# A change to a kernel

A Trainium2 kernel in raw Bass. Each change is traced through the code before it is run; then its result is given, and at the end why.

## The inputs

From the reference program:

~~~python
kernel_name = 'mk_dlrm_tower_d1_rec_r8_f6beb6'
~~~

The reference program's inputs, by name, type and shape:

~~~text
dense_ctx: float32 [2048, 16]
ids: int32 [2048, 40]
tbl_0: float32 [1250, 32]
tbl_1: float32 [1250, 32]
tbl_2: float32 [1000, 32]
tbl_3: float32 [1000, 32]
tbl_4: float32 [125000, 32]
tbl_5: float32 [125000, 32]
tbl_6: float32 [1250, 32]
tbl_7: float32 [12500, 32]
tbl_8: float32 [12500, 32]
tbl_9: float32 [125000, 32]
tbl_10: float32 [1000, 32]
tbl_11: float32 [1000, 32]
tbl_12: float32 [125000, 32]
tbl_13: float32 [1250, 32]
tbl_14: float32 [1000, 32]
tbl_15: float32 [1250, 32]
tbl_16: float32 [12500, 32]
tbl_17: float32 [1000, 32]
tbl_18: float32 [1250, 32]
tbl_19: float32 [1000, 32]
tbl_20: float32 [12500, 32]
tbl_21: float32 [1000, 32]
tbl_22: float32 [12500, 32]
tbl_23: float32 [1250, 32]
tbl_24: float32 [1000, 32]
tbl_25: float32 [12500, 32]
tbl_26: float32 [12500, 32]
tbl_27: float32 [1000, 32]
tbl_28: float32 [125000, 32]
tbl_29: float32 [12500, 32]
tbl_30: float32 [1000, 32]
tbl_31: float32 [1000, 32]
tbl_32: float32 [12500, 32]
tbl_33: float32 [12500, 32]
tbl_34: float32 [1000, 32]
tbl_35: float32 [1000, 32]
tbl_36: float32 [1250, 32]
tbl_37: float32 [125000, 32]
tbl_38: float32 [12500, 32]
tbl_39: float32 [12500, 32]
W_top1: float32 [32, 512]
b_top1: float32 [512]
W_top2: float32 [512, 256]
b_top2: float32 [256]
W_top3: float32 [256, 1]
L0_rec_W: float32 [780, 32, 32]
L0_rec_dense_w: float32 [780, 16]
L0_rec_dense_b: float32 [16]
L0_rec_gamma: float32 [16]
L0_rec_beta: float32 [16]
~~~

## The kernel

This version passes the check below. Lines that stand in the diff are not repeated here, as marked.

~~~python
import concourse.bass as bass
from concourse import mybir
from contextlib import ExitStack
F32 = mybir.dt.float32
F32R = mybir.dt.float32r
I32 = mybir.dt.int32
ALU = mybir.AluOpType
ACT = mybir.ActivationFunctionType
P = 128
# ... lines 10 to 86 stand in the diff
    H1, H2 = w2.shape
    M1, M2 = H1 // P, H2 // P
    C = w1.shape[0]
    assert BLOCKS >= 4 and BLOCKS % 2 == 0 and M1 == 4 and M2 == 2
    with ExitStack() as ctx:
        def sb(name, shape, dt=F32):
            return ctx.enter_context(nc.sbuf_tensor(name, shape, dt))
# ... lines 94 to 119 stand in the diff
        a2 = a1[:, 0:M2, :]
        y_sb = sb("y_sb", [1, BS])
# ... lines 122 to 133 stand in the diff
        dense_in = sem("dense_in")
        params_in = sem("params_in")
        ids_in = [sem(f"ids_in{s}") for s in range(2)]
        context_in = [sem(f"context_in{s}") for s in range(2)]
        gathered = [sem(f"gathered{g}") for g in range(GROUPS)]
        high_weights = sem("high_weights")
        low_weights = sem("low_weights")
        constants = sem("constants")
# ... lines 142 to 162 stand in the diff
                self.k, self.half, self.parity, self.first, self.last = k, half, parity, first, last
            def before(self):
                return Step(self.k - 1, self.half - (1 - self.parity), 1 - self.parity)
            def after(self):
                return Step(self.k + 1, self.half + self.parity, 1 - self.parity)
        def each_block(engine, emit):
            emit(Step(0, 0, 0, first=True))
            with engine.Fori(0, BLOCKS // 2 - 1) as i:
                emit(Step(2 * i + 1, i, 1))
                emit(Step(2 * i + 2, i + 1, 0))
            emit(Step(BLOCKS - 1, BLOCKS // 2 - 1, 1, last=True))
        ACT_STEPS = 9
        NORM_STEPS = 3
        @block.sync
        def _(sp):
            for piece in range(PIECES):
                s = piece % STAGES
                if piece >= STAGES:
                    sp.wait_ge(high_weights, piece - STAGES + 1)
                    sp.wait_ge(low_weights, piece - STAGES + 1)
                for copy in range(2):
                    sp.dma_start(staging[s][copy * E:(copy + 1) * E, :],
                                 w_units[:, piece * PIECE:(piece + 1) * PIECE]).then_inc(weights_in[s], 16)
        @block.gpsimd
        def _(pool):
            pool.memset(identity[:], 0.0).then_inc(constants, 1)
# ... lines 189 to 237 stand in the diff
                act.dma_start(ids_sb[:, b.parity, :, :],
                              ids[bass.ds(b.k * BS, BS), :].rearrange("(t p) f -> p t f", p=P)
                              ).then_inc(ids_in[b.parity], 16)
            def load_context(b):
                act.dma_start(z_cat[D:C, b.parity, :], ctx_t[:, bass.ds(b.k * BS, BS)]
# ... lines 243 to 255 stand in the diff
            act.dma_start(b1_sb[:, :], b1).then_inc(params_in, 16)
            act.dma_start(b2_sb[:, :], b2).then_inc(params_in, 16)
            def split_high(b, g):
                act.wait_ge(gathered[g], BT * GROUP * 16 * (b.k + 1))
                if not b.first or g >= XS_RING:
# ... lines 261 to 274 stand in the diff
                        last = act.activation(slot[half * 64:(half + 1) * 64, :, odd, :],
# ... lines 276 to 293 stand in the diff
                    act.activation(sq_sb[:, :], mlp_ps[0:D, 0, :], ACT.Square).then_inc(mlp_act, 1)
                    act.activation(hc_sb[:, :], mlp_ps[0:D, 0, :], ACT.Copy).then_inc(mlp_act, 1)
                elif stage == "variance":
                    act.activation(std_sb[:, :], mlp_ps[0:D, 0, :], ACT.Sqrt, bias=eps_sb[:, :]
                                   ).then_inc(mlp_act, 1)
                elif stage in ("up_low", "up_high"):
                    for m in range(2):
                        c = 2 * (stage == "up_high") + m
                        act.activation(a1[:, c, :], mlp_ps[:, m, :], ACT.Relu, bias=b1_sb[:, c:c + 1]
                                       ).then_inc(mlp_act, 1)
                elif stage == "middle_3":
                    for m in range(2):
                        last = act.activation(a2[:, m, :], mlp_ps[:, m, :], ACT.Relu,
                                              bias=b2_sb[:, m:m + 1])
                    last.then_inc(mlp_act, 1)
                elif stage == "out":
                    act.activation(y_sb[:, :], mlp_ps[0:1, 0, :], ACT.Copy).then_inc(mlp_act, 1)
                    act.wait_ge(mlp_act, done + ACT_STEPS)
                    act.dma_start(out[bass.ds(b.k * BS, BS), :].rearrange("b o -> o b"), y_sb[:, :]
# ... lines 313 to 360 stand in the diff
                dve.wait_ge(high_weights, piece + 1)
# ... lines 362 to 404 stand in the diff
                dve.wait_ge(normed, NORM_STEPS * b.k + 1)
                dve.tensor_tensor(rstd_sb[:, :], hc_sb[:, :], rstd_sb[:, :], ALU.mult).then_inc(normed, 1)
                dve.wait_ge(normed, NORM_STEPS * b.k + 2)
                dve.tensor_scalar(z_cat[0:D, b.parity, :], rstd_sb[:, :], gamma_sb[:, :], beta_sb[:, :],
# ... lines 409 to 428 stand in the diff
                if not b.first or g >= 1:
                    pe.wait_ge(movers_ready, seq)
                for pair in range(2):
                    for t in range(BT):
                        last = pe.matmul(
                            mover_ps[:, pair, t * P:(t + 1) * P],
                            x_split[:, g % XS_RING, t, 2 * pair:2 * pair + 2, :, :].rearrange("p f h e -> p (f h e)"),
                            identity_r[:, :], start=True, stop=True)
# ... lines 437 to 485 stand in the diff
                if stage == "center":
                    pe.wait_ge(h_copied, b.k + 1)
                elif stage == "variance":
                    pe.wait_ge(mlp_act, done + 2)
            def mlp(b, stage):
                done = ACT_STEPS * b.k
                if stage == "center":
                    last = pe.matmul(mlp_ps[0:D, 0, :], centering[:, :], h_sb[:, :], start=True, stop=True)
                elif stage == "variance":
                    last = pe.matmul(mlp_ps[0:D, 0, :], averaging[:, :], sq_sb[:, :], start=True, stop=True)
                elif stage in ("up_low", "up_high"):
                    if stage == "up_low":
                        pe.wait_ge(mlp_act, done + 3)
                        pe.wait_ge(normed, NORM_STEPS * (b.k + 1))
                        pe.wait_ge(context_in[b.parity], 16 * (b.half + 1))
                    else:
                        pe.wait_ge(mlp_act, done + 5)
                    for m in range(2):
                        c = 2 * (stage == "up_high") + m
                        last = pe.matmul(mlp_ps[:, m, :], w1_sb[:, c * P:(c + 1) * P], z_cat[:, b.parity, :],
                                         start=True, stop=True)
                elif stage != "out":
                    quarter = int(stage[-1])
                    if quarter == 0:
                        pe.wait_ge(mlp_act, done + 7)
                    m = quarter // 2
                    for c in range(quarter % 2 * 2, quarter % 2 * 2 + 2):
                        last = pe.matmul(mlp_ps[:, m, :], w2_sb[:, c, m * P:(m + 1) * P], a1[:, c, :],
                                         start=(c == 0), stop=(c == M1 - 1))
                else:
                    pe.wait_ge(mlp_act, done + 8)
                    for c in range(M2):
# ... lines 518 to 552 stand in the diff
    import numpy as np
    pair = {}
    for i in range(FIELDS):
# ... lines 556 to 577 stand in the diff
def kernel(**inputs):
# ... lines 579 to 590 stand in the diff
    arrays = {name: np.ascontiguousarray(a) for name, a in arrays.items()}
    nc = bacc.Bacc("TRN2", target_bir_lowering=False, num_devices=1)
    aps = {name: nc.dram_tensor(f"in_{name}", a.shape, mybir.dt.from_np(a.dtype), kind="ExternalInput").ap()
           for name, a in arrays.items()}
    out = nc.dram_tensor("out", (arrays["ids"].shape[0], 1), F32, kind="ExternalOutput").ap()
    tables = [aps.pop(f"tbl_{f}") for f in range(FIELDS)]
    interaction_tower(nc, tables=tables, out=out, **aps)
    result = run_bass_kernel_spmd(nc, [{f"in_{name}": a for name, a in arrays.items()}], core_ids=[0])
    return result.results[0]["out"]
~~~

## The check

Each version is built for the chip and then run in the instruction-level simulator with its race detector on. The run must end, and the outputs must be finite and agree with the reference within bounds. A version can fail by a data race, a semaphore race, a deadlock, NaN or inf, wrong values, a read of memory that it has not written, or a refusal by the build. The simulator fills memory that was never written with NaN and refuses most reads of bytes that still belong to an earlier tile.

## Change 1, to the kernel above

~~~diff
--- before.py
+++ after.py
@@ -10,77 +10,54 @@
 FIELDS = 40
 E = 32
 GROUP = 4
-OCTET = 8
 GROUPS = FIELDS // GROUP
-OCTETS = FIELDS // OCTET
 D = 16
+QUADS = 4
 LN_EPS = 1e-3
 BS = 256
 BT = BS // P
-def units_of(j):
-    octet, r = divmod(j, OCTET)
-    own = [] if r == 0 else [("S", octet)] if r <= GROUP else [("D", octet)]
-    return [("D", o) for o in range(octet)] + own
-SIZE = {"S": 1, "D": 2}
 def plan():
-    tiles, left = [], []
-    for j in range(FIELDS):
-        work = units_of(j)
-        while len(work) >= 2:
-            tiles.append([(j, *w) for w in work[:2]])
-            work = work[2:]
-        if work and left and left[0][1:] != (*work[0],):
-            tiles.append(left)
-            left = []
-        left += [(j, *w) for w in work]
-        full = 2 if j < GROUP + 1 or left and left[0][1] == "D" else 4
-        if left and (len(left) == full or j in (OCTET - 1, OCTET)):
-            tiles.append(left)
-            left = []
-    return tiles + [left] * bool(left)
+    tiles = []
+    for g in range(GROUPS):
+        left = []
+        for j in range(GROUP * g, GROUP * (g + 1)):
+            n = g + (j > GROUP * g)
+            tiles += [[(j, w, TILE_UNITS)] for w in range(0, n - n % TILE_UNITS, TILE_UNITS)]
+            if n % TILE_UNITS:
+                seg = (j, n - n % TILE_UNITS, n % TILE_UNITS)
+                if left and (left[-1][1:] != seg[1:] or (len(left) + 1) * seg[2] > TILE_UNITS):
+                    tiles.append(left)
+                    left = []
+                left = left + [seg]
+        tiles += [left] * bool(left)
+    return tiles
+TILE_UNITS = 4
 TILES = plan()
 NT = len(TILES)
-TILE_UNITS = 4
 RING = 3
-assert NT % 2 == 1 and NT % RING == 0
-STEP_OF = [max(seg[0] for seg in tile) for tile in TILES]
-assert STEP_OF == sorted(STEP_OF)
-TILES_BEFORE = [sum(t < j for t in STEP_OF) for j in range(FIELDS + 1)]
-GROUP_USED = [1 + max(i for i, tile in enumerate(TILES) if any(seg[0] // GROUP == g for seg in tile))
-              for g in range(GROUPS)]
-DIRECT_FROM, DIRECT_EVERY = 28, 8
-def doubles_in(i):
-    return sum(kind == "D" for _, kind, _ in TILES[i])
-def is_added(i):
-    return doubles_in(i) > 0 and not (i >= DIRECT_FROM and i % DIRECT_EVERY == 0)
-SUMS_BEFORE = [sum(is_added(i) for i in range(n)) for n in range(NT + 1)]
-NSUM = SUMS_BEFORE[NT]
-SEGMENTS = [seg for tile in TILES for seg in tile]
-UNIT_AT, SEGMENT_AT = {}, {}
-for seg in SEGMENTS:
-    UNIT_AT[seg] = sum(SIZE[other[1]] for other in SEGMENT_AT)
-    SEGMENT_AT[seg] = len(SEGMENT_AT)
-UNITS = sum(SIZE[seg[1]] for seg in SEGMENTS)
-SINGLE_AT = {seg: n for n, seg in enumerate(seg for seg in SEGMENTS if seg[1] == "S")}
-DOUBLE_AT = {seg: n for n, seg in enumerate(seg for seg in SEGMENTS if seg[1] == "D")}
-SINGLES, DOUBLES = len(SINGLE_AT), len(DOUBLE_AT)
-WINDOW_UNITS = 3 * OCTETS
-def window_at(kind, octet):
-    return 3 * octet + (kind == "D")
+assert NT % 2 == 0 and NT % RING == 0
+TILES_BEFORE = [sum(tile[0][0] < GROUP * g for tile in TILES) for g in range(GROUPS + 1)]
+GROUP_OF = [tile[0][0] // GROUP for tile in TILES]
+UNITS_IN = [sum(seg[2] for seg in tile) for tile in TILES]
+UNITS_BEFORE = [sum(UNITS_IN[:i]) for i in range(NT + 1)]
+UNITS = UNITS_BEFORE[NT]
 PIECES = 21
 PIECE = UNITS // PIECES * P
 assert UNITS % PIECES == 0
-FRONT_AT = [38, 0, 5] + [GROUP * g - 3 for g in range(3, GROUPS)]
-SPLIT_FIRST = {3: 8, 4: 12, 5: 16, 6: 20, 7: 24, 8: 28, 9: 31}
-SPLIT_FIRST_NEXT = {0: 35, 1: 37, 2: 38, 3: 39}
-SPLIT = {4: 3, 5: 10, 6: 16, 7: 21, 8: 25, 9: 29}
-SPLIT_NEXT = {0: 30, 1: 33, 2: 35, 3: 37}
-MLP_AT = {24: "center", 25: "variance", 27: "up_low", 28: "up_high", 29: "middle_0", 30: "middle_1",
-          31: "middle_2", 32: "middle_3", 34: "out"}
-MLP_NORM_AT = 26
-MLP_STAGES = len(MLP_AT)
+CONTRACT_LAG = 3
+def inside(g, share):
+    return TILES_BEFORE[g] + int(share * (TILES_BEFORE[g + 1] - TILES_BEFORE[g] - 1))
+SPLIT_AFTER = {inside(g, 0.3): (g + 1) % GROUPS for g in range(GROUPS)}
+FRONT_AFTER = {inside(g, 0.6): (g + 1) % GROUPS for g in range(GROUPS)}
+FIRST_SPLIT_PIECE = 6
+COPY_H_AFTER = CONTRACT_LAG - 1
+MLP_AFTER = {20: "center", 23: "variance", 28: "up_low", 30: "up_high", 33: "middle_0", 34: "middle_1",
+             36: "middle_2", 37: "middle_3", 41: "out"}
+MLP_NORM_AFTER = 25
+STORED_AFTER = 55
+MLP_STAGES = len(MLP_AFTER)
 XS_RING = 5
-def interaction_tower(nc, ids, tables, w_units, dw_doubles, dw_singles, dense_b, gamma, beta, ctx_t,
+def interaction_tower(nc, ids, tables, w_units, dw, dense_b, gamma, beta, ctx_t,
                       w1, b1, w2, b2, w3, out):
     B = ids.shape[0]
     BLOCKS = B // BS
@@ -94,26 +71,25 @@
         def sem(name):
             return ctx.enter_context(nc.semaphore(name))
         w_split = sb("w_split", [P, UNITS * P], F32R)
-        dwd = sb("dwd", [P, DOUBLES, D])
-        dws = sb("dws", [P, SINGLES, D])
-        windows = sb("windows", [P, 2, WINDOW_UNITS, BS])
+        dw_sb = sb("dw_sb", [P, UNITS, D])
+        windows = sb("windows", [P, 2, GROUPS, BS])
         movers = sb("movers", [P, 2, GROUP, BS], F32R)
-        x_nat = sb("x_nat", [P, OCTETS, BT, OCTET * E])
+        x_nat = sb("x_nat", [P, GROUPS, BT, GROUP * E])
         x_split = sb("x_split", [P, XS_RING, BT, GROUP, 2, E], F32R)
         products = sb("products", [P, RING, TILE_UNITS, BS])
-        sums = sb("sums", [P, RING, 2, BS])
         ids_sb = sb("ids_sb", [P, 2, BT, FIELDS], I32)
         identity = sb("identity", [P, P])
         identity_r = sb("identity_r", [P, P], F32R)
-        centering = sb("centering", [D, D])
+        centering = sb("centering", [P, D])
         averaging = sb("averaging", [D, D])
-        db_sb, gamma_sb, beta_sb = sb("db_sb", [D, 1]), sb("gamma_sb", [D, 1]), sb("beta_sb", [D, 1])
+        db_sb, gamma_sb, beta_sb = sb("db_sb", [P, 1]), sb("gamma_sb", [D, 1]), sb("beta_sb", [D, 1])
         w1_sb = sb("w1_sb", [C, H1])
         w2_sb = sb("w2_sb", [P, M1, H2])
         w3_sb = sb("w3_sb", [P, M2])
         b1_sb, b2_sb = sb("b1_sb", [P, M1]), sb("b2_sb", [P, M2])
-        h_sb, hc_sb, sq_sb = sb("h_sb", [D, BS]), sb("hc_sb", [D, BS]), sb("sq_sb", [D, BS])
-        std_sb, rstd_sb = h_sb, sq_sb
+        h_sb = sb("h_sb", [P, BS])
+        hc_sb, sq_sb, std_sb = sb("hc_sb", [D, BS]), sb("sq_sb", [D, BS]), sb("std_sb", [D, BS])
+        rstd_sb = sq_sb
         eps_sb = sb("eps_sb", [D, 1])
         z_cat = sb("z_cat", [C, 2, BS])
         a1 = sb("a1", [P, M1, BS])
@@ -122,12 +98,12 @@
         flats = [windows[0:64, 1, :, :].rearrange("p u b -> p (u b)"),
                  products[0:64, :, :, :].rearrange("p r u b -> p (r u b)")]
         staging = [flat[:, s * PIECE:(s + 1) * PIECE]
-                   for flat, size in zip(flats, (WINDOW_UNITS * BS, RING * TILE_UNITS * BS))
+                   for flat, size in zip(flats, (GROUPS * BS, RING * TILE_UNITS * BS))
                    for s in range(size // PIECE)]
         STAGES = len(staging)
         t_ps = ctx.enter_context(nc.psum_tensor("t_ps", [P, 2, TILE_UNITS, BS], F32))
         mover_ps = ctx.enter_context(nc.psum_tensor("mover_ps", [P, 2, BS], F32))
-        window_ps = ctx.enter_context(nc.psum_tensor("window_ps", [P, 2, BS], F32))
+        window_ps = ctx.enter_context(nc.psum_tensor("window_ps", [P, 2 * BS], F32))
         h_ps = ctx.enter_context(nc.psum_tensor("h_ps", [P, 2 * BS], F32))
         mlp_ps = ctx.enter_context(nc.psum_tensor("mlp_ps", [P, 2, BS], F32))
         weights_in = [sem(f"weights_in{s}") for s in range(len(staging))]
@@ -142,21 +118,19 @@
         identity_rounded = sem("identity_rounded")
         high_split = sem("high_split")
         low_split = sem("low_split")
+        h_cleared = sem("h_cleared")
         movers_transposed = sem("movers_transposed")
         windows_transposed = sem("windows_transposed")
         movers_ready = sem("movers_ready")
         windows_ready = sem("windows_ready")
         t_ready = sem("t_ready")
         multiplied = sem("multiplied")
-        added = sem("added")
         contracted = sem("contracted")
         h_copied = sem("h_copied")
         mlp_mm = sem("mlp_mm")
         mlp_act = sem("mlp_act")
         normed = sem("normed")
         out_done = sem("out_done")
-        def rows_of(g):
-            return x_nat[:, g // 2, :, g % 2 * GROUP * E:(g % 2 + 1) * GROUP * E]
         block = ctx.enter_context(nc.Block())
         class Step:
             def __init__(self, k, half, parity, first=False, last=False):
@@ -189,49 +163,37 @@
             pool.memset(centering[:], -1.0 / D).then_inc(constants, 1)
             pool.memset(averaging[:], 1.0 / D).then_inc(constants, 1)
             pool.memset(eps_sb[:], LN_EPS).then_inc(constants, 1)
-            pool.wait_ge(constants, 4)
-            pool.affine_select(out=identity[:], in_=identity[:], compare_op=ALU.not_equal, fill=1.0, base=0,
-                               pattern=[[-1, P]], channel_multiplier=1).then_inc(constants, 1)
-            pool.affine_select(out=centering[:], in_=centering[:], compare_op=ALU.not_equal,
-                               fill=1.0 - 1.0 / D, base=0, pattern=[[-1, D]], channel_multiplier=1
-                               ).then_inc(constants, 1)
-            def wait_for_slot(b, g):
+            waits_carrier = pool.alloc_register("waits_carrier")
+            pool.reg_mov(waits_carrier, 0)
+            def finish_constants():
+                pool.wait_ge(constants, 4)
+                pool.affine_select(out=identity[:], in_=identity[:], compare_op=ALU.not_equal, fill=1.0,
+                                   base=0, pattern=[[-1, P]], channel_multiplier=1).then_inc(constants, 1)
+                for q in range(QUADS):
+                    pool.affine_select(out=centering[:], in_=centering[:], compare_op=ALU.not_equal,
+                                       fill=1.0 - 1.0 / D, base=-32 * q, pattern=[[-1, D]],
+                                       channel_multiplier=1).then_inc(constants, 1)
+                    pool.wait_ge(constants, 6 + q)
+            def gather(b, g):
                 if g == 0:
                     pool.wait_ge(ids_in[b.parity], 16 * (b.half + 1))
                 if not b.first:
-                    pool.wait_ge(high_split, GROUPS * (b.k - 1) + g + 1)
                     pool.wait_ge(low_split, GROUPS * (b.k - 1) + g + 1)
-                    pool.wait_ge(windows_transposed, GROUPS * (b.k - 1) + (g | 1) + 1)
-            def gather(b, g):
+                    pool.wait_ge(windows_transposed, GROUPS * (b.k - 1) + g + 1)
+                    pool.reg_add(waits_carrier, waits_carrier, 1)
                 for t in range(BT):
                     for f in range(GROUP):
                         field = GROUP * g + f
                         pool.indirect_dma_start(
-                            rows_of(g)[:, t, f * E:(f + 1) * E], None, tables[field][:, :],
+                            x_nat[:, g, t, f * E:(f + 1) * E], None, tables[field][:, :],
                             bass.IndirectOffsetOnAxis(ap=ids_sb[:, b.parity, t, field:field + 1], axis=0)
                         ).then_inc(gathered[g], 16)
-            def split_low(b, g):
-                seq = GROUPS * b.k + g
-                pool.wait_ge(gathered[g], BT * GROUP * 16 * (b.k + 1))
-                pool.wait_ge(high_split, seq + 1)
-                xs = x_split[:, g % XS_RING, :, :, :, :]
-                pool.tensor_tensor(xs[:, :, :, 1, :],
-                                   rows_of(g).rearrange("p t (f e) -> p t f e", e=E),
-                                   xs[:, :, :, 0, :].bitcast(F32),
-                                   ALU.subtract).then_inc(low_split, 1)
-            LAG = 2
             def emit(b):
                 for g in range(GROUPS):
-                    wait_for_slot(b, g)
-                    if g >= LAG:
-                        split_low(b, g - LAG)
-                    elif not b.first:
-                        split_low(b.before(), g - LAG + GROUPS)
                     gather(b, g)
+                    if b.first and g == 0:
+                        finish_constants()
             each_block(pool, emit)
-            final = Step(BLOCKS - 1, BLOCKS // 2 - 1, 1)
-            for g in range(GROUPS - LAG, GROUPS):
-                split_low(final, g)
         @block.scalar
         def _(act):
             def load_ids(b):
@@ -243,13 +205,12 @@
                               ).then_inc(context_in[b.parity], 16)
             load_ids(Step(0, 0, 0))
             for dst, src in ((db_sb, dense_b), (gamma_sb, gamma), (beta_sb, beta)):
-                act.dma_start(dst[:, :], src.rearrange("(d o) -> d o", o=1)).then_inc(params_in, 16)
-            for s in range(OCTET):
-                act.dma_start(dwd[s * D:(s + 1) * D, :, :],
-                              dw_doubles[s:s + 1, :, :].broadcast_to([D, DOUBLES, D])).then_inc(dense_in, 16)
+                if dst is db_sb:
+                    act.wait_ge(h_cleared, 2)
+                act.dma_start(dst[0:D, :], src.rearrange("(d o) -> d o", o=1)).then_inc(params_in, 16)
             for s in range(GROUP):
-                act.dma_start(dws[s * E:(s + 1) * E, :, :],
-                              dw_singles[s:s + 1, :, :].broadcast_to([E, SINGLES, D])).then_inc(dense_in, 16)
+                act.dma_start(dw_sb[s * E:(s + 1) * E, :, :], dw[s:s + 1, :, :].broadcast_to([E, UNITS, D])
+                              ).then_inc(dense_in, 16)
             act.dma_start(w1_sb[:, :], w1).then_inc(params_in, 16)
             act.dma_start(w2_sb[:, :, :], w2.rearrange("(m p) n -> p m n", p=P)).then_inc(params_in, 16)
             act.dma_start(w3_sb[:, :], w3).then_inc(params_in, 16)
@@ -261,14 +222,14 @@
                     act.wait_ge(movers_transposed, GROUPS * b.k + g - XS_RING + 1)
                 xs = x_split[:, g % XS_RING, :, :, :, :]
                 act.activation(xs[:, :, :, 0, :],
-                               rows_of(g).rearrange("p t (f e) -> p t f e", e=E),
+                               x_nat[:, g, :, :].rearrange("p t (f e) -> p t f e", e=E),
                                ACT.Copy).then_inc(high_split, 1)
             def evacuate(b, g):
                 seq = GROUPS * b.k + g
                 act.wait_ge(movers_transposed, seq + 1)
                 if not b.first or g >= 2:
                     behind = b if g >= 2 else b.before()
-                    act.wait_ge(t_ready, NT * behind.k + GROUP_USED[(g - 2) % GROUPS])
+                    act.wait_ge(t_ready, NT * behind.k + TILES_BEFORE[(g - 2) % GROUPS + 1])
                 slot = movers[:, g % 2, :, :].rearrange("p (a c) b -> p a c b", c=2)
                 for odd in range(2):
                     for half in range(2):
@@ -276,18 +237,11 @@
                                               mover_ps[odd * 64:(odd + 1) * 64, :, :], ACT.Copy)
                 last.then_inc(movers_ready, 1)
                 act.wait_ge(windows_transposed, seq + 1)
-                octet = g // 2
                 if g == 0 and not b.first:
                     act.wait_ge(multiplied, NT * (b.k - 1) + 1)
-                if g % 2 == 0:
-                    act.activation(windows[:, b.parity, window_at("S", octet), :], window_ps[:, 0, :], ACT.Copy
-                                   ).then_inc(windows_ready, 1)
-                else:
-                    at = window_at("D", octet)
-                    act.activation(windows[:, b.parity, at:at + 2, :], window_ps[:, :, :],
-                                   ACT.Copy).then_inc(windows_ready, 1)
+                act.activation(windows[:, b.parity, g, :], window_ps[:, 0:BS], ACT.Copy).then_inc(windows_ready, 1)
             def mlp(b, stage):
-                stage_no = list(MLP_AT.values()).index(stage)
+                stage_no = list(MLP_AFTER.values()).index(stage)
                 act.wait_ge(mlp_mm, MLP_STAGES * b.k + stage_no + 1)
                 done = ACT_STEPS * b.k
                 if stage == "center":
@@ -313,48 +267,49 @@
                                   ).then_inc(out_done, 16)
             def copy_h(b):
                 act.wait_ge(contracted, NT * (b.k + 1))
-                act.activation(h_sb[:, :], h_ps[32 * b.parity:32 * b.parity + D, 0:BS], ACT.Identity,
+                act.activation(h_sb[:, :], h_ps[:, 0:BS], ACT.Identity,
                                bias=db_sb[:, :]).then_inc(h_copied, 1)
-            act.wait_ge(constants, 6)
+            act.wait_ge(constants, 9)
             act.activation(identity_r[:, :], identity[:, :], ACT.Copy).then_inc(identity_rounded, 1)
-            split_at_piece = {5: 0, 11: 1, 18: 2}
             for piece in range(PIECES):
                 s = piece % STAGES
                 act.wait_ge(weights_in[s], 32 * (piece // STAGES + 1))
                 act.activation(w_split[0:64, piece * PIECE:(piece + 1) * PIECE], staging[s][:, :], ACT.Copy
                                ).then_inc(high_weights, 1)
-                if piece in split_at_piece:
-                    split_high(Step(0, 0, 0, first=True), split_at_piece[piece])
+                if piece == FIRST_SPLIT_PIECE:
+                    split_high(Step(0, 0, 0, first=True), 0)
             evacuate(Step(0, 0, 0, first=True), 0)
             act.wait_ge(params_in, 8 * 16)
             def emit(b):
                 if not b.last:
                     load_ids(b.after())
                 load_context(b)
-                for j in range(FIELDS):
-                    if j == 6 and not b.first:
+                for i in range(NT):
+                    if i == COPY_H_AFTER and not b.first:
                         copy_h(b.before())
-                    if j == 39 and not b.first:
+                    if i in MLP_AFTER and not b.first:
+                        mlp(b.before(), MLP_AFTER[i])
+                    if i == STORED_AFTER and not b.first:
                         act.wait_ge(out_done, 16 * b.k)
-                    if j in MLP_AT and not b.first:
-                        mlp(b.before(), MLP_AT[j])
-                    for g in range(GROUPS):
-                        if (SPLIT_FIRST if b.first else SPLIT).get(g) == j:
-                            split_high(b, g)
-                        if (SPLIT_FIRST_NEXT if b.first else SPLIT_NEXT).get(g) == j and not b.last:
-                            split_high(b.after(), g)
-                        if FRONT_AT[g] == j and g > 0:
-                            evacuate(b, g)
-                    if j == FRONT_AT[0] and not b.last:
-                        evacuate(b.after(), 0)
+                    for events, do in ((FRONT_AFTER, evacuate), (SPLIT_AFTER, split_high)):
+                        if i in events and (events[i] > 0 or not b.last):
+                            do(b if events[i] > 0 else b.after(), events[i])
             each_block(act, emit)
             final = Step(BLOCKS - 1, BLOCKS // 2 - 1, 1)
             copy_h(final)
-            for stage in MLP_AT.values():
+            for stage in MLP_AFTER.values():
                 mlp(final, stage)
             act.wait_ge(out_done, 16 * BLOCKS)
         @block.vector
         def _(dve):
+            dve.memset(h_ps[:, :], 0.0).then_inc(h_cleared, 1)
+            dve.memset(db_sb[:, :], 0.0).then_inc(h_cleared, 1)
+            def split_low(b, g):
+                dve.wait_ge(high_split, GROUPS * b.k + g + 1)
+                dve.wait_ge(gathered[g], BT * GROUP * 16 * (b.k + 1))
+                xs = x_split[:, g % XS_RING, :, :, :, :]
+                dve.tensor_tensor(xs[:, :, :, 1, :], x_nat[:, g, :, :].rearrange("p t (f e) -> p t f e", e=E),
+                                  xs[:, :, :, 0, :].bitcast(F32), ALU.subtract).then_inc(low_split, 1)
             for piece in range(PIECES):
                 s = piece % STAGES
                 dve.wait_ge(weights_in[s], 32 * (piece // STAGES + 1))
@@ -362,43 +317,23 @@
                 at = slice(piece * PIECE, (piece + 1) * PIECE)
                 dve.tensor_tensor(w_split[64:P, at], staging[s][:, :], w_split[0:64, at].bitcast(F32),
                                   ALU.subtract).then_inc(low_weights, 1)
+                if piece == FIRST_SPLIT_PIECE:
+                    split_low(Step(0, 0, 0, first=True), 0)
             dve.wait_ge(params_in, 8 * 16)
-            def window_of(b, tile):
-                w = windows[:, b.parity, :, :]
-                (_, kind, octet), n = tile[0], len(tile)
-                at, size = window_at(kind, octet), SIZE[kind]
-                if n == 1:
-                    return size, w[:, at:at + size, :], None
-                if tile[1][1:] == tile[0][1:]:
-                    return size * n, w[:, at:at + size, :].rearrange("p u b -> p (u b)").unsqueeze(1
-                                     ).broadcast_to([P, n, size * BS]), n
-                if tile[1][1] == "S":
-                    return 3, w[:, at:at + 3, :], None
-                two = w[:, at - 1:at + 5, :].rearrange("p (d u) b -> p d (u b)", d=2)
-                return 4, two[:, :, BS:3 * BS], 2
             def multiply(b, i):
-                tile = TILES[i]
                 n = NT * b.k + i
                 dve.wait_ge(t_ready, n + 1)
-                if TILES_BEFORE[STEP_OF[i]] == i:
-                    dve.wait_ge(windows_ready, GROUPS * b.k + STEP_OF[i] // GROUP + 1)
+                if TILES_BEFORE[GROUP_OF[i]] == i:
+                    dve.wait_ge(windows_ready, GROUPS * b.k + GROUP_OF[i] + 1)
                 if not b.first or i >= RING:
                     dve.wait_ge(contracted, n + 1 - RING)
-                size, window, parts = window_of(b, tile)
-                dst = products[:, i % RING, 0:size, :]
-                t = t_ps[:, (i + b.parity) % 2, 0:size, :]
-                if parts:
-                    dst = dst.rearrange("p (n u) b -> p n (u b)", n=parts)
-                    t = t.rearrange("p (n u) b -> p n (u b)", n=parts)
+                segments = len(TILES[i])
+                _, w, count = TILES[i][0]
+                window = windows[:, b.parity, w:w + count, :].rearrange("p u b -> p (u b)")
+                dst = products[:, i % RING, 0:UNITS_IN[i], :].rearrange("p (s u) b -> p s (u b)", s=segments)
+                t = t_ps[:, i % 2, 0:UNITS_IN[i], :].rearrange("p (s u) b -> p s (u b)", s=segments)
+                window = window.unsqueeze(1).broadcast_to([P, segments, count * BS])
                 dve.tensor_tensor(dst, t, window, ALU.mult).then_inc(multiplied, 1)
-            def add(b, i):
-                if not is_added(i):
-                    return
-                dve.wait_ge(multiplied, NT * b.k + i + 1)
-                nd = doubles_in(i)
-                pair = products[:, i % RING, 0:2 * nd, :].rearrange("p (d h) b -> p d h b", h=2)
-                dve.tensor_tensor(sums[:, i % RING, 0:nd, :], pair[:, :, 0, :], pair[:, :, 1, :], ALU.add
-                                  ).then_inc(added, 1)
             def norm(b):
                 dve.wait_ge(mlp_act, ACT_STEPS * b.k + 3)
                 dve.reciprocal(rstd_sb[:, :], std_sb[:, :]).then_inc(normed, 1)
@@ -409,20 +344,15 @@
                                   ALU.mult, ALU.add).then_inc(normed, 1)
             def emit(b):
                 for i in range(NT):
-                    if i == TILES_BEFORE[MLP_NORM_AT] and not b.first:
+                    multiply(b, i)
+                    if i == MLP_NORM_AFTER and not b.first:
                         norm(b.before())
-                    multiply(b, i)
-                    if i >= 1:
-                        add(b, i - 1)
-                    elif not b.first:
-                        add(b.before(), NT - 1)
+                    if i in SPLIT_AFTER and (SPLIT_AFTER[i] > 0 or not b.last):
+                        split_low(b if SPLIT_AFTER[i] > 0 else b.after(), SPLIT_AFTER[i])
             each_block(dve, emit)
-            final = Step(BLOCKS - 1, BLOCKS // 2 - 1, 1)
-            add(final, NT - 1)
-            norm(final)
+            norm(Step(BLOCKS - 1, BLOCKS // 2 - 1, 1))
         @block.tensor
         def _(pe):
-            CONTRACT_LAG = 3
             def transpose_group(b, g):
                 seq = GROUPS * b.k + g
                 pe.wait_ge(low_split, seq + 1)
@@ -437,49 +367,33 @@
                 last.then_inc(movers_transposed, 1)
                 if not b.first or g >= 1:
                     pe.wait_ge(windows_ready, seq)
-                if g % 2 == 0:
-                    pe.wait_ge(gathered[g], BT * GROUP * 16 * (b.k + 1))
-                    for t in range(BT):
-                        last = pe.transpose(window_ps[:, 0, t * P:(t + 1) * P], rows_of(g)[:, t, :], identity[:, :])
-                else:
-                    pe.wait_ge(gathered[g], BT * GROUP * 16 * (b.k + 1))
-                    for half in range(2):
-                        for t in range(BT):
-                            last = pe.transpose(window_ps[:, half, t * P:(t + 1) * P],
-                                                x_nat[:, g // 2, t, half::2], identity[:, :])
+                pe.wait_ge(gathered[g], BT * GROUP * 16 * (b.k + 1))
+                for t in range(BT):
+                    last = pe.transpose(window_ps[:, t * P:(t + 1) * P], x_nat[:, g, t, :], identity[:, :])
                 last.then_inc(windows_transposed, 1)
             def interact(b, i):
                 n = NT * b.k + i
-                if TILES_BEFORE[STEP_OF[i]] == i:
-                    pe.wait_ge(movers_ready, GROUPS * b.k + STEP_OF[i] // GROUP + 1)
+                if TILES_BEFORE[GROUP_OF[i]] == i:
+                    pe.wait_ge(movers_ready, GROUPS * b.k + GROUP_OF[i] + 1)
                 if not isinstance(n, int) or n >= 2:
                     pe.wait_ge(multiplied, n - 1)
                 at = 0
-                for seg in TILES[i]:
-                    j = seg[0]
-                    for u in range(UNIT_AT[seg], UNIT_AT[seg] + SIZE[seg[1]]):
-                        last = pe.matmul(t_ps[:, (i + b.parity) % 2, at, :], w_split[:, u * P:(u + 1) * P],
+                for j, _, count in TILES[i]:
+                    for _ in range(count):
+                        u = UNITS_BEFORE[i] + at
+                        last = pe.matmul(t_ps[:, i % 2, at, :], w_split[:, u * P:(u + 1) * P],
                                          movers[:, j // GROUP % 2, j % GROUP, :], start=True, stop=True)
                         at += 1
                 last.then_inc(t_ready, 1)
             def contract(b, i):
-                if is_added(i):
-                    pe.wait_ge(added, NSUM * b.k + SUMS_BEFORE[i + 1])
-                else:
-                    pe.wait_ge(multiplied, NT * b.k + i + 1)
-                acc = h_ps[32 * b.parity:32 * b.parity + D, 0:BS]
-                parts, at = [], 0
-                for q, seg in enumerate(TILES[i]):
-                    if seg[1] == "S":
-                        parts.append((dws[:, SINGLE_AT[seg], :], products[:, i % RING, at, :]))
-                    elif is_added(i):
-                        parts.append((dwd[:, DOUBLE_AT[seg], :], sums[:, i % RING, q, :]))
-                    else:
-                        parts += [(dwd[:, DOUBLE_AT[seg], :], products[:, i % RING, at + h, :]) for h in range(2)]
-                    at += SIZE[seg[1]]
-                for q, (dw, moving) in enumerate(parts):
-                    last = pe.matmul(acc, dw, moving, start=(i == 0 and q == 0),
-                                     stop=(i == NT - 1 and q == len(parts) - 1))
+                pe.wait_ge(multiplied, NT * b.k + i + 1)
+                if i == 0 and not b.first:
+                    pe.wait_ge(h_copied, b.k)
+                for at in range(UNITS_IN[i]):
+                    u = UNITS_BEFORE[i] + at
+                    q = u % QUADS
+                    last = pe.matmul(h_ps[32 * q:32 * q + D, 0:BS], dw_sb[:, u, :], products[:, i % RING, at, :],
+                                     start=(u < QUADS), stop=(u >= UNITS - QUADS))
                 last.then_inc(contracted, 1)
             def mlp_waits(b, stage):
                 done = ACT_STEPS * b.k
@@ -518,35 +432,33 @@
                         last = pe.matmul(mlp_ps[0:1, 0, :], w3_sb[:, c:c + 1], a2[:, c, :],
                                          start=(c == 0), stop=(c == M2 - 1))
                 last.then_inc(mlp_mm, 1)
-            pe.wait_ge(constants, 6)
+            pe.wait_ge(constants, 9)
             pe.wait_ge(identity_rounded, 1)
             transpose_group(Step(0, 0, 0, first=True), 0)
             pe.wait_ge(low_weights, PIECES)
             pe.wait_ge(high_weights, PIECES)
-            pe.wait_ge(dense_in, 16 * (OCTET + GROUP))
+            pe.wait_ge(dense_in, 16 * GROUP)
+            pe.wait_ge(h_cleared, 1)
             pe.wait_ge(params_in, 8 * 16)
             def emit(b):
-                for j in range(FIELDS):
-                    if j in MLP_AT and not b.first:
-                        mlp_waits(b.before(), MLP_AT[j])
-                    for g in range(1, GROUPS):
-                        if FRONT_AT[g] == j:
-                            transpose_group(b, g)
-                    if j == FRONT_AT[0] and not b.last:
-                        transpose_group(b.after(), 0)
-                    for i in range(TILES_BEFORE[j], TILES_BEFORE[j + 1]):
-                        interact(b, i)
-                        if i == TILES_BEFORE[j] and j in MLP_AT and not b.first:
-                            mlp(b.before(), MLP_AT[j])
-                        if i >= CONTRACT_LAG:
-                            contract(b, i - CONTRACT_LAG)
-                        elif not b.first:
-                            contract(b.before(), NT + i - CONTRACT_LAG)
+                for i in range(NT):
+                    stage = None if b.first else MLP_AFTER.get(i)
+                    if stage:
+                        mlp_waits(b.before(), stage)
+                    interact(b, i)
+                    if stage:
+                        mlp(b.before(), stage)
+                    if i >= CONTRACT_LAG:
+                        contract(b, i - CONTRACT_LAG)
+                    elif not b.first:
+                        contract(b.before(), NT + i - CONTRACT_LAG)
+                    if i in FRONT_AFTER and (FRONT_AFTER[i] > 0 or not b.last):
+                        transpose_group(b if FRONT_AFTER[i] > 0 else b.after(), FRONT_AFTER[i])
             each_block(pe, emit)
             final = Step(BLOCKS - 1, BLOCKS // 2 - 1, 1)
             for i in range(NT - CONTRACT_LAG, NT):
                 contract(final, i)
-            for stage in MLP_AT.values():
+            for stage in MLP_AFTER.values():
                 mlp_waits(final, stage)
                 mlp(final, stage)
 def layouts(w, dense_w):
@@ -556,22 +468,15 @@
         for j in range(i + 1, FIELDS):
             pair[i, j] = len(pair)
     w_units = np.zeros((E, UNITS, P), w.dtype)
-    dw_doubles = np.zeros((OCTET, DOUBLES, D), dense_w.dtype)
-    dw_singles = np.zeros((GROUP, SINGLES, D), dense_w.dtype)
-    for seg in SEGMENTS:
-        j, kind, octet = seg
-        rows = E // SIZE[kind]
-        for s in range(P // rows):
-            i = OCTET * octet + s
-            if i >= j:
-                continue
-            for h in range(SIZE[kind]):
-                w_units[:, UNIT_AT[seg] + h, s * rows:(s + 1) * rows] = w[pair[i, j]][h::SIZE[kind], :].T
-            if kind == "D":
-                dw_doubles[s, DOUBLE_AT[seg]] = dense_w[pair[i, j]]
-            else:
-                dw_singles[s, SINGLE_AT[seg]] = dense_w[pair[i, j]]
-    return w_units.reshape(E, UNITS * P), dw_doubles, dw_singles
+    dw = np.zeros((GROUP, UNITS, D), dense_w.dtype)
+    order = [(j, first + n) for tile in TILES for j, first, count in tile for n in range(count)]
+    for u, (j, window) in enumerate(order):
+        for s in range(GROUP):
+            i = GROUP * window + s
+            if i < j:
+                w_units[:, u, s * E:(s + 1) * E] = w[pair[i, j]].T
+                dw[s, u] = dense_w[pair[i, j]]
+    return w_units.reshape(E, UNITS * P), dw
 def by_partition(v):
     import numpy as np
     return np.asarray(v).reshape(-1, P).T
@@ -579,12 +484,12 @@
     import numpy as np
     import concourse.bacc as bacc
     from concourse.bass_utils import run_bass_kernel_spmd
-    w_units, dw_doubles, dw_singles = layouts(np.asarray(inputs["L0_rec_W"]), np.asarray(inputs["L0_rec_dense_w"]))
+    w_units, dw = layouts(np.asarray(inputs["L0_rec_W"]), np.asarray(inputs["L0_rec_dense_w"]))
     arrays = {"ids": inputs["ids"]}
     for f in range(FIELDS):
         arrays[f"tbl_{f}"] = inputs[f"tbl_{f}"]
     arrays.update(
-        w_units=w_units, dw_doubles=dw_doubles, dw_singles=dw_singles,
+        w_units=w_units, dw=dw,
         dense_b=inputs["L0_rec_dense_b"], gamma=inputs["L0_rec_gamma"], beta=inputs["L0_rec_beta"],
         ctx_t=np.asarray(inputs["dense_ctx"]).T, w1=inputs["W_top1"], b1=by_partition(inputs["b_top1"]),
         w2=inputs["W_top2"], b2=by_partition(inputs["b_top2"]), w3=by_partition(inputs["W_top3"]))
~~~

### Trace

1. The diff in order.
   - Planner: `OCTET` units go; tiles become `(j, first window, count)` with `TILE_UNITS = 4`. `SPLIT_AFTER` and `FRONT_AFTER` replace `FRONT_AT` and the `SPLIT*` tables.
   - Buffers: `dw_sb`, `windows` of 10 units and `x_nat` by group; `sums` goes; `centering`, `db_sb` and `h_sb` have 128 rows; `window_ps` is one bank.
   - Semaphores: `h_cleared` is new, `added` is gone.
   - Pool: `affine_select` for each of 4 quadrants; `split_low` is gone; `waits_carrier` is added.
   - Scalar: parameter loads, `evacuate`, `copy_h` and a new `emit` indexed by tile.
   - Vector: memsets of `h_ps` and `db_sb`, `split_low` moved here, simpler `multiply`.
   - Tensor: `transpose_group`, `interact`, `contract` over four quadrants of `h_ps`, new `emit`.
   - Host: `layouts` and the input names.

2. Planner by hand. Field j = 4g has n = g and the other three have n = g + 1, so a group has 4g + 3 units and the sum is 180 + 30 = 210. 210 % 21 = 0 and `PIECE` = 1280. Tiles per group: 1, 3, 4, 4, 5, 7, 8, 8, 9, 11, total 60. Both asserts hold (60 is even and divisible by 3). `TILES_BEFORE` = 0, 1, 4, 8, 12, 17, 24, 32, 40, 49, 60. The host's `order` walks tiles, segments and windows exactly as `interact` counts `UNITS_BEFORE[i] + at`, so weights match units.

3. Space. SBUF bytes per partition: w_split 107520, dw_sb 13440, windows 20480, movers 8192, x_nat 10240, x_split 10240, products 12288, then roughly 19 KB of small tensors: about 201600. The limit is about 208 KiB = 212992, with more than 5 KiB left. PSUM: t_ps 4 banks, and mover, window, h and mlp one each, total 8. Both fit.

4. Constants. Four memsets bring `constants` to 4; identity makes 5; the four centering selects make 6, 7, 8, 9, with `wait_ge(constants, 6 + q)` between them. ACT and PE wait for 9, which is reachable. Could `finish_constants()` be blocked behind `gather(b, 0)`? The gather waits for `ids_in`, whose load is ACT's first instruction, before any blocking wait. Closed.

5. `db_sb`. The memset on the Vector engine precedes the DMA into rows 0:16 through `act.wait_ge(h_cleared, 2)`. Neither of the two memsets waits for anything. Rows 16 and up are written before `copy_h` reads them. Closed.

6. Weight phase. The staging areas are 2560 // 1280 = 2 in windows and 3072 // 1280 = 2 in products, so `STAGES` = 4. SP waits for both high and low before reuse. At piece 6 ACT runs `split_high(first, 0)`, so `high_split` = 1. DVE then runs `split_low(first, 0)` after `wait_ge(high_split, 1)`, so `low_split` = 1. After the constants PE runs `transpose_group(0)`: `movers_transposed` = 1 and `windows_transposed` = 1. ACT runs `evacuate(first, 0)`: `movers_ready` = 1 and `windows_ready` = 1. This prologue completes. DVE writes products only after its own last `low_weights` instruction had waited for `high_weights` 21.

7. The event tables. `inside(g, share)` adds `int(share * (tiles in group - 1))`.
   - Share 0.3 gives SPLIT_AFTER = {0: 1, 1: 2, 4: 3, 8: 4, 13: 5, 18: 6, 26: 7, 34: 8, 42: 9, 52: 0}.
   - Share 0.6 gives FRONT_AFTER = {0: 1, 2: 2, 5: 3, 9: 4, 14: 5, 20: 6, 28: 7, 36: 8, 44: 9, 55: 0}.
   - Group 0 has one tile, so both shares give index 0. Splits normally precede fronts, but at i = 0 they coincide. In what order does each engine take them?

8. ACT's order at i = 0 of the first block. The line is `for events, do in ((FRONT_AFTER, evacuate), (SPLIT_AFTER, split_high)):`. The front event comes first: key 0, value 1 > 0, so `evacuate(b, 1)`, and only then `split_high(b, 1)`. `evacuate` starts with `act.wait_ge(movers_transposed, seq + 1)`, seq = 1, so it needs 2. The value is 1.

9. Who raises `movers_transposed` to 2? Only `transpose_group(b, 1)`, which PE emits after tile 0's `interact`. It starts with `pe.wait_ge(low_split, seq + 1)`, needing 2. The value is 1. The next increment is DVE's `split_low(b, 1)`, after `multiply(b, 0)`; it starts with `dve.wait_ge(high_split, GROUPS * b.k + g + 1)`, needing 2. The value is 1.

10. Who raises `high_split` to 2? Only `split_high` on ACT. Its one prologue call is group 0 at `FIRST_SPLIT_PIECE`; the old `split_at_piece` table, which split groups 0, 1 and 2 early, is removed. The second call is the `split_high(b, 1)` standing behind the blocked `evacuate(b, 1)`. The Trainium skill (PSUM page) states that the ScalarE queue is strict FIFO, and a wait stands in that engine's own stream, so nothing overtakes it. The cycle closes: ACT waits for PE, PE for DVE, DVE for ACT. No timing enters it.

11. Does anything fail before this stop? Until then PE does tile 0: it waits `movers_ready` 1, met, and writes 3 units of `t_ps` slot 0. DVE waits `t_ready` 1 and `windows_ready` 1, both met, and writes products slot 0. No contraction happens in block 0 before i = 3. Pool's first-block gathers write distinct groups of `x_nat` after `ids_in`. All reads so far have written bytes: matmul operands come from complete `w_split` and `movers`. `tensor_tensor` in `multiply` has one PSUM input, which is legal. The narrower `window_ps` is read by ACT only after `windows_transposed`. Nothing earlier turns up.

12. Later places, briefly. The four accumulation groups in `h_ps` lie in different quadrants of one bank; the Trainium skill (PSUM page) says `first_mm` clears by bank and quadrant, so their starts do not disturb one another. `contract` for i = 0 waits for `h_copied`. Rows 16 to 31 of each quadrant keep the memset's zeros. None of this is reached.

13. Weighing. The cycle at i = 0 of block 0 is certain on every schedule, and the prologue before it has ordered accesses. The forecast is a deadlock, with ACT at `movers_transposed` >= 2, PE at `low_split` >= 2 and DVE at `high_split` >= 2.

Verdict before the run: it deadlocks (chance of passing: 2 in 100).

### Result

The version deadlocked.

~~~text
DeadlockException: Deadlock detected!
simulate(): machine quiescent with 12 timeline(s) still parked — deadlock:
  Core 0: ACT waits for PE, PE waits for DVE, DVE waits for ACT.
  The program has branches, so an instruction said to be still to come may never run.
  Core 0: ACT is stuck at I-1345 (Activation, kernel.py:236): movers_transposed (Sem127) is 1 and must be >= 2. PE I-3409 (Matmult, kernel.py:363) would add 1, but comes 4 instructions after I-3405, where PE is stuck; 38 more instructions would add to it.
  Core 0: PE is stuck at I-3405 (EventSemaphore, just before kernel.py:363): low_split (Sem125) is 1 and must be >= 2. DVE I-2147 (TensorTensor, kernel.py:311) would add 1, but comes 1 instruction after I-2146, where DVE is stuck; 38 more instructions would add to it.
  Co
~~~

## Trying a fix

Steps 8 to 10 found this cycle: ACT at `movers_transposed` 1 of 2, PE at `low_split` 1 of 2, DVE at I-2146, whose `high_split` line the cut message omits. The repair must put `split_high` before `evacuate` where both tables share key 0; the ACT tuple alone decides that.

~~~diff
--- before.py
+++ after.py
@@ -292,5 +292,5 @@
                     if i == STORED_AFTER and not b.first:
                         act.wait_ge(out_done, 16 * b.k)
-                    for events, do in ((FRONT_AFTER, evacuate), (SPLIT_AFTER, split_high)):
+                    for events, do in ((SPLIT_AFTER, split_high), (FRONT_AFTER, evacuate)):
                         if i in events and (events[i] > 0 or not b.last):
                             do(b if events[i] > 0 else b.after(), events[i])
~~~

At i = 0 ACT now raises `high_split` to 2 before it waits, so DVE can raise `low_split` and PE `movers_transposed`. Every other split key lies below its group's front key, so only key 0 changes order. Counts and space stay the same. Later blocks run for the first time: `copy_h` at 2 precedes the `h_copied` wait at 3, and the MLP stages find their waits met. The four-quadrant accumulation in `h_ps` and the left-out lines remain the risk. Chance of passing: 88 in 100.

The patched version passed the check.

The pass confirms that ACT's new order breaks the cycle and that the later blocks, with the four-quadrant accumulation in `h_ps`, run clean in the simulator; the patched version was not run on a chip. The patch cures the fault and gives up no overlap: `evacuate(b, 1)` could not finish without that split. The order of events changes at key 0 alone. No other printed place needs mending.

## Why change 1 failed

The rule comes from the code and the message: a producer queued behind its own transitive consumer never runs. Before the change, ACT's loop tested both split tables before `FRONT_AT` for each `g` within a `j`, and `split_at_piece` had already split groups 0, 1 and 2. A chip would hang too: the Trainium skill (debugging hangs) lists unsatisfiable semaphore waits as a cause of hangs. Not run there.

The trace in hindsight. The forecast before the first run was right. Step 8 decided it, by noticing that both events share key 0 and that `evacuate` is taken first; steps 9 and 10 hold as well. The recount agrees: 210 units, 60 tiles, both event tables, and `PIECE` 1280.

One remark in step 11 is false, without effect on the verdict: `window_ps` is not narrower, since `[P, 2, BS]` and `[P, 2 * BS]` are both 512 fp32 values per partition, one bank. Step 1's "`window_ps` is one bank" is therefore no change of size either; only the part that is used shrinks, to `0:BS`. Step 12's "waits for `h_copied`" applies only under `not b.first`.

The failing run did not reach the quadrant accumulation of step 12; the patched version ran it and passed.

To carry over. When a schedule is rebuilt from computed positions, list the indices where two events coincide, above all in the shortest group, and check that each engine's tie order issues the producer before the wait that depends on it through other engines.
